# A change to a kernel

A Trainium2 kernel in raw Bass. Each change is traced through the code before it is run; then its result is given, and at the end why.

## The inputs

From the reference program:

~~~python
kernel_name = 'mk_xattn_ffn_d2_seqx_r4_0da4d4'
~~~

The reference program's inputs, by name, type and shape:

~~~text
x: float32 [16, 112, 256]
ctx_1024: float32 [16, 375, 256]
L0_xattn_Wqkv: float32 [256, 768]
L0_xattn_bqkv: float32 [768]
L0_xattn_Wqkv_aux: float32 [256, 768]
L0_xattn_bqkv_aux: float32 [768]
L0_xattn_Wo: float32 [256, 256]
L0_xattn_bo: float32 [256]
L0_xattn_g: float32 [16]
L0_ffn_W1: float32 [8, 256, 512]
L0_ffn_b1: float32 [8, 512]
L0_ffn_W2: float32 [8, 512, 256]
L0_ffn_b2: float32 [8, 256]
L0_ffn_Wr: float32 [256, 8]
L0_ffn_br: float32 [8]
L1_xattn_Wk: float32 [256, 256]
L1_xattn_Wv: float32 [256, 256]
L1_xattn_bv: float32 [256]
L1_xattn_Wq: float32 [256, 256]
L1_xattn_bq: float32 [256]
L1_xattn_Wo: float32 [256, 256]
L1_xattn_bo: float32 [256]
L1_ffn_Wg: float32 [256, 16]
L1_ffn_w1: float32 [16, 256, 1024]
L1_ffn_w2: float32 [16, 1024, 256]
~~~

## The kernel

This version passes the check below. Parts that the changes do not touch are left out, as marked.

~~~python
import math
from contextlib import ExitStack
import concourse.bass as bass
from concourse import mybir
F32 = mybir.dt.float32
BF16 = mybir.dt.bfloat16
I32 = mybir.dt.int32
ALU = mybir.AluOpType
ACT = mybir.ActivationFunctionType
AX = mybir.AxisListType.X
B, T, D = 16, 112, 256
S = 375
H, DH = 16, 16
KC, NC = 125, 3
CHUNKS = ((0, 128), (128, 128), (256, S - 256))
KV = S + T
# ... lines 17 to 20 left out
QK = NT * DH
ROWS = QK + 6
HG = 4
P = 128
E0, F0 = 8, 512
ROW_TILES = B * T // P
TILES = ROW_TILES + E0 - 1
E1, F1 = 16, 1024
C1 = (B * T) // E1
N = B * T
REGION = N + P
ROW0 = D + 1
# ... lines 33 to 44 left out
        self.parity = c % 2
# ... lines 46 to 53 left out
    def count(self, per=1, plus=0):
        const = per * self.c + plus
        assert const > (0 if self.looped() else -1)
        return const if isinstance(self.i, int) else self.i * (self.unroll * per) + const
# ... lines 58 to 69 left out
def steps(engine, step, n, first, last, end, unroll=2):
# ... lines 71 to 85 left out
def program(nc, a, out):
    with ExitStack() as ctx:
        g = Shared()
        g.nc = nc
        def sb(name, shape, dt=F32, where=ctx):
            return where.enter_context(nc.sbuf_tensor(name, shape, dt))
        def sem(name):
            handle = nc.alloc_semaphore(name=name)
            if g.phase_sems is not None:
                g.phase_sems.append(handle)
            return handle
# ... lines 97 to 104 left out
        def dram(name, shape, dt=F32):
            return nc.dram_tensor(name, shape, dt, kind="Internal").ap()
        def keep_busy(to, times):
            for _ in range(times):
                nc.tensor.matmul(to[:, 0:P], g.ident[:, :], g.ident[:, :], start=True, stop=True)
        g.sb, g.sem, g.dram, g.keep_busy = sb, sem, dram, keep_busy
        g.psum = ctx.enter_context(nc.psum_tensor("psum", [P, 8, 512], F32))
        g.bank = [g.psum[:, k, :] for k in range(8)]
        g.xs = sb("xs", [T, B, D])
        g.ident = sb("ident", [P, P])
# ... lines 115 to 118 left out
        g.sorted0 = dram("sorted0", (E0 * REGION + P, ROW0))
        g.made0 = dram("made0", (N, D))
        g.sorted1 = dram("sorted1", (E1 * C1, ROW1))
        g.w_qk = sb("a1_w_qk", [P, 2, D])
        g.w_vo = sb("a1_w_vo", [P, 2, D])
        g.u = sb("a1_u", [P, 2])
        g.row = sb("a1_row", [T, D])
        g.wg = sb("a1_wg", [P, 2, E1])
        g.s_w0 = sem("experts0_loaded")
        g.s_w2 = sem("experts0_down_loaded")
        g.s_qk = sem("qk_loaded")
        g.s_vo = sem("vo_loaded")
        g.s_biases = sem("biases_loaded")
        g.s_b1 = sem("b1_loaded")
        g.s_b2 = sem("b2_loaded")
        g.s_zero = sem("sorted_cleared")
        g.acc = [sb(f"counts{p}", [T, E0], BF16) for p in range(2)]
        g.empty = sb("empty", [P, ROW0])
        g.made_first = g.empty[0:T, 0:D]
        g.s_made = [sem(f"made_loaded{p}") for p in range(2)]
        g.s_rows = [sem(f"rows_loaded{p}") for p in range(2)]
# ... lines 140 to 142 left out
        g.s_ring1 = [sem(f"w1_loaded{k}") for k in range(4)]
        g.s_ring2 = [sem(f"w2_loaded{k}") for k in range(4)]
# ... lines 145 to 150 stand in the diff
        g.x_first = [sb(f"e1_x_in{k}", [C1, ROW1]) for k in range(2)]
        phase(attention1, nc, a, out, g)
        phase(ffn1, nc, a, out, g)
def ffn0_views(g):
    k2 = F0 // P
    late = g.stacks[:, 1:3, :].rearrange("p s n -> p (s n)")
    g.w2 = late[:, 0:E0 * k2 * D].rearrange("p (e k d) -> p e k d", e=E0, k=k2)
    last = g.stacks[:, 0, :]
    at = 0
    def part(words, pattern=None, **sizes):
# ... lines 161 to 165 left out
    g.weights = {n: part(2 * D, "p (k d) -> p k d", k=2) for n in ("Wk", "Wv", "Wq", "Wo")}
    g.b2 = part(E0 * D, "p (e d) -> p e d", e=E0)
    g.b1_rows = part(P)[0:E0 * k2, :]
    g.bq, g.bv = part(2), part(2)
def attention0(nc, a, g_):
    sem, dram, psum, bank, xs, ident, ident16 = g_.sem, g_.dram, g_.psum, g_.bank, g_.xs, g_.ident, g_.ident16
    neg_half, eps = g_.neg_half, g_.eps
    with ExitStack() as phase:
        def sb(name, shape, dt=F32):
            return g_.sb(name, shape, dt, phase)
        taken = 0
        def early(shape, dt=F32):
# ... lines 178 to 186 left out
        w_x = early([P, 2, 3 * D])
        w_aux = early([P, 2, 2 * D])
        wo = sb("wo", [P, 2, D])
        w_p = early([P, 2, 3, 2, P])
# ... lines 191 to 206 left out
        k_rest = early([P, 2, KV])
# ... lines 208 to 222 left out
        mixed = sb("mixed", [P, 2, T])
        sides = normed[0:ROWS, :, :, :].rearrange("t g s d -> t (g s d)").bitcast(BF16)[:, 0:KV]
# ... lines 225 to 237 stand in the diff
        s_mr = [sem(f"max_ready{p}") for p in range(2)]
        block = phase.enter_context(nc.Block())
        @block.sync
        def _(sp):
            def load_context(n):
                rows = a["ctx_1024"][n.at()]
# ... lines 244 to 268 left out
                        sp.sem_inc(s["sp_turns"], 1)
# ... lines 270 to 283 left out
                    sp.sem_inc(s["sp_turns"], 1)
# ... lines 285 to 295 left out
            def load_later(b):
# ... lines 297 to 304 left out
                if b.c == B + 3:
                    sp.wait_ge(s["logits_mm"], 16 * B)
                    for n in ("Wq", "Wk", "Wo", "Wv"):
                        loaded = g_.s_qk if n in ("Wq", "Wk") else g_.s_vo
                        sp.dma_start(g_.weights[n], a["L1_xattn_" + n].rearrange("(k p) d -> p k d", p=P)).then_inc(loaded, 16)
                    for b_, n in ((g_.bq, "L1_xattn_bq"), (g_.bv, "L1_xattn_bv")):
                        for k in range(2):
# ... lines 312 to 317 stand in the diff
                step(b)
                load_later(b)
            unrolled_steps(sp, whole_step)
            for p in range(2):
                sp.wait_ge(s_spill[p], 16 * B // 2)
            sp.wait_ge(g_.s_w0, 16 * E0)
            sp.wait_ge(g_.s_zero, 16)
        @block.gpsimd
        def _(pool):
# ... lines 327 to 351 left out
            def add_c(b):
                pool.wait_ge(s["xn_ready"], b.count(1, 1))
                row = xs[:, b.at(), :].rearrange("t o d -> t (o d)")
                nc.gpsimd.tensor_tensor(row, row, c_wide[:, :], ALU.add).then_inc(s["xc_ready"], 1)
            def step(b):
# ... lines 357 to 364 left out
                if b.real():
                    for k, (rest, parts, need) in enumerate(((q_rest, q_parts, 5), (k_rest, k_parts, 6))):
                        pool.wait_ge(s["rest_done"], b.count(6, need))
                        pool.sem_inc(s["pool_turns"], 1)
                        nc.gpsimd.tensor_copy(parts[b.parity][:, 1, :, :], rest[:, :, :]).then_inc(s["mid_done"], 1)
# ... lines 370 to 375 stand in the diff
            r.scattered_all(pool)
        @block.scalar
        def _(act):
            act.dma_start(w_x[:, :, :], a["L0_xattn_Wqkv"].rearrange("(a p) n -> p a n", p=P)).then_inc(s["w_loaded"], 16)
            act.dma_start(w_aux[:, :, :], a["L0_xattn_Wqkv_aux"][:, D:3 * D].rearrange("(a p) n -> p a n", p=P)).then_inc(s["w_loaded"], 16)
            g_row = a["L0_xattn_g"].rearrange("(o h) -> o h", o=1)
            act.dma_start(g_wide[:, :], g_row.broadcast_to((P, H))).then_inc(s["out_loaded"], 16)
            for o, name in enumerate(("L0_xattn_bqkv", "L0_xattn_bqkv_aux")):
                row = a[name][2 * D:3 * D].rearrange("(o n) -> o n", o=1)
# ... lines 385 to 388 left out
            def load_rest():
# ... lines 390 to 392 left out
                for p in range(3):
                    wide = sides[QK:ROWS, :].rearrange("k (o n) -> k o n", o=1).broadcast_to((ROWS - QK, H, KV))
                    act.dma_start(k_stack[p][QK:ROWS, :, :], wide).then_inc(s["sides_ready"], 16)
            def mixed_out(n, u):
                act.wait_ge(s["mixed_mm"], n.count(2, u + 1))
# ... lines 398 to 403 stand in the diff
            def step(b):
                if (b - 3).real():
# ... lines 406 to 417 left out
                if b.real():
# ... lines 419 to 421 left out
                    nc.scalar.copy(xt[b.parity][:, :, :], bank[0][:, 0:2 * T].rearrange("p (a t) -> p a t", a=2)).then_inc(s["xt_ready"], 1)
                    act.wait_ge(s["ct_mm"], b.count(1, 1))
                    if (b - 2).real():
                        act.wait_ge(s_spill[b.parity], (b - 2).turn(16, 16))
                    for h in range(2):
# ... lines 427 to 432 stand in the diff
                    if (b - 3).real():
                        act.wait_ge(s_mr[(b - 3).parity], (b - 3).turn(16, 16))
                    nc.scalar.copy(mt[:, :], bank[3][0:QK, 256:256 + T // 2].bitcast(BF16)).then_inc(s["mt_ready"], 1)
                    act.wait_ge(s["mt_ready"], n.count(1, 1))
                    act.dma_start(q_stack[n.third][QK:ROWS, :, :], mt[:, :]).then_inc(s_mr[n.parity], 16)
                if (b - 1).real():
# ... lines 439 to 444 left out
                    nc.scalar.copy(v[n.parity][0:last_rows, 2, :, 0:DH],
                                   bank[1][0:last_rows, 0:D].rearrange("p (h d) -> p h d", h=H)).then_inc(s["v_ready"], 1)
                    nc.scalar.copy(v[n.parity][0:T, 3, :, 0:DH],
                                   bank[1][0:T, D:2 * D].rearrange("p (h d) -> p h d", h=H)).then_inc(s["v_ready"], 1)
# ... lines 449 to 454 stand in the diff
                    if not b.looped() and b.c == 0:
# ... lines 456 to 474 left out
        def _(dve):
# ... lines 476 to 481 left out
                dve.sem_inc(s["dve_turns"], 1)
# ... lines 483 to 501 left out
            def gates():
# ... lines 503 to 509 left out
                for o in range(2):
                    row = bv[o].rearrange("t (h d) -> t h d", h=H)
                    wide = gate[0:T, o, :].rearrange("t (h o) -> t h o", o=1).broadcast_to((T, H, DH))
# ... lines 513 to 519 left out
            def normalise(n, u):
# ... lines 521 to 523 left out
                dve.sem_inc(s["dve_turns"], 1)
# ... lines 525 to 527 left out
                nc.vector.tensor_tensor(normed[:, :, :, :].rearrange("t g s (j d) -> t (g s j) d", d=DH), turned[:, :, 0:DH],
                                        inv_sum[u][:, :].rearrange("t (k o) -> t k o", o=1).broadcast_to((T, H, DH)), ALU.mult).then_inc(s["scaled"], 1)
# ... lines 530 to 535 stand in the diff
            def rest_qk(b):
                for h in range(2):
                    for o, (rest, high) in enumerate(((k_rest[:, h, S:KV], k_parts[b.parity][:, 0, h, S:KV]), (q_rest[:, h, :], q_parts[b.parity][:, 0, h, :]))):
                        nc.vector.scalar_tensor_tensor(out=rest, in0=bank[2][:, (2 * h + o) * T:(2 * h + o + 1) * T],
                                                       scalar=bias_t[:, h, 1 - o:2 - o], in1=high,
                                                       op0=ALU.add, op1=ALU.subtract).then_inc(s["rest_done"], 1)
            def step(b):
# ... lines 543 to 588 left out
                if (b - 3).real():
                    n = b - 3
                    dve.wait_ge(s["wo_mm"], n.count(1, 1))
# ... lines 592 to 597 stand in the diff
                    dve.wait_ge(s["c_mm"], 1)
                    nc.vector.tensor_tensor(c_wide[:, :], bank[5][0:T, 0:D], c_wide[:, :], ALU.add).then_inc(s["c_ready"], 1)
            unrolled_steps(dve, step)
        @block.tensor
        def _(pe):
# ... lines 603 to 645 left out
            def logits(n, k):
# ... lines 647 to 652 left out
                for j in range(4):
                    h = 4 * g + j
                    first = h * KV + lo
                    wide = min(P, H * KV - first)
# ... lines 657 to 659 left out
            def values(n, k):
# ... lines 661 to 665 left out
                for j in range(4):
                    h = 4 * g + j
                    col = (2 * (g % 2) + o) * T
# ... lines 669 to 674 stand in the diff
                                               ident[0:keys, 0:keys])
# ... lines 676 to 681 left out
            def step(b):
# ... lines 683 to 786 left out
                if (b - 3).real():
# ... lines 788 to 792 left out
                        last = nc.tensor.matmul(bank[1][0:T, 0:D], mixed[:, h, :], wo[:, h, :], start=(h == 0), stop=(h == 1))
# ... lines 794 to 802 stand in the diff
        return g.sb(f"{tag}_{name}", shape, dt, phase)
    r = Shared()
    r.number = sb("number", [T, B])
    r.down = sb("down", [T, experts])
    r.before = sb("before", [T, T], BF16)
    r.ones = sb("ones", [T, T], BF16)
# ... lines 809 to 814 left out
    r.over = sb("over", [T, 1])
# ... lines 816 to 864 left out
    def count(pe, n):
        pe.wait_ge(s["chosen"], n.count(1, 1))
        if (n - 1).real():
            pe.wait_ge(s["placing"], (n - 1).count(PLACING, 2))
        nc.tensor.matmul(counts, r.before[:, :], r.onehot[:, :], start=True, stop=False)
        nc.tensor.matmul(counts, r.ones[:, :], acc[n.parity][:, :], start=False, stop=True).then_inc(s["counted"], 1)
    def place_rows(dve, n, limit=None):
        dve.wait_ge(s["counted"], n.count(1, 1))
        nc.vector.tensor_tensor(acc[1 - n.parity][:, :], acc[n.parity][:, :], r.onehot[:, :], ALU.add).then_inc(s["placing"], 1)
        nc.vector.tensor_tensor(r.mine[:, :], counts, r.onehot[:, :], ALU.mult).then_inc(s["placing"], 1)
        dve.wait_ge(s["placing"], n.count(PLACING, 2))
        nc.vector.tensor_reduce(r.place[:, :], r.mine[:, :], AX, ALU.add).then_inc(s["placing"], 1)
# ... lines 877 to 879 left out
            nc.vector.tensor_scalar(r.over[:, :], r.place[:, :], float(limit), float(experts * region), ALU.is_ge, ALU.mult).then_inc(s["over"], 1)
# ... lines 881 to 888 left out
        pool.sem_inc(s["pool_turns"], 1)
# ... lines 890 to 895 left out
    r.constants, r.choose, r.count, r.place_rows, r.place_done = constants, choose, count, place_rows, place_done
# ... lines 897 to 902 left out
    def sb(name, shape, dt=F32):
        return g.sb(f"r0_{name}", shape, dt, phase)
# ... lines 905 to 912 left out
    r.rows = [sb(f"rows{p}", [T, ROW0]) for p in range(2)]
    r.xt = sb("xt", [P, 2, T])
    r.own = s
    acc, width = g.acc, ROW0
# ... lines 917 to 922 left out
        dve.sem_inc(s["dve_turns"], 1)
        nc.vector.bn_stats(r.stat[:, :], xs[:, n.at(), :].rearrange("t o d -> t (o d)")).then_inc(s["stats"], 1)
        dve.wait_ge(s["stats"], n.count(1, 1))
        dve.sem_inc(s["dve_turns"], 1)
# ... lines 927 to 959 left out
def ffn0(nc, a, g):
# ... lines 961 to 1108 stand in the diff
            x_in = [tb(f"t0_in{k}", [P, ROW0]) for k in range(4)]
            index = [tb(f"t0_index{k}", [P, 1], I32) for k in range(4)]
            xt2 = [tb(f"t0_xt{p}", [P, 2, P]) for p in range(2)]
            w1_now = [tb(f"t0_w1_{p}", [P, 2, F0]) for p in range(2)]
            hid = [tb(f"t0_hid{p}", [P, K2, P]) for p in range(2)]
# ... lines 1114 to 1120 left out
            with block:
                @block.sync
                def _(sp):
                    def load(j):
                        at = sp.value_load(offset_i[0:1, j.at()], min_val=0, max_val=E0 * REGION)
                        if (j - 4).real():
                            sp.wait_ge(s["x_mm"], (j - 4).count(1, 1))
# ... lines 1128 to 1134 stand in the diff
                        places = g.sorted1[part * P:(part + 1) * P, :].rearrange("p (h n) -> p h n", h=2)
                        empty = g.empty[:, :].rearrange("p (o n) -> p o n", o=1).broadcast_to((P, 2, ROW0))
                        sp.dma_start(places, empty).then_inc(g.s_zero, 16)
# ... lines 1138 to 1151 left out
                def _(pool):
                    def step(j):
                        if j.real():
                            pool.wait_ge(s_in[j.quarter], j.turn(16, 16, 4))
                            pool.sem_inc(s["pool_turns"], 1)
                            if (j - 4).real():
                                pool.wait_ge(s_out[j.parity], (j - 4).turn(16, 16))
                                pool.sem_inc(s["pool_turns"], 1)
                            nc.gpsimd.tensor_copy(index[j.quarter][:, :], x_in[j.quarter][:, D:D + 1]).then_inc(s["index_ready"], 1)
                        if (j - 1).real():
                            n = j - 1
                            pool.wait_ge(s["index_ready"], n.count(1, 1))
                            pool.wait_ge(s["down_copy"], n.count(1, 1))
                            pool.sem_inc(s["pool_turns"], 1)
# ... lines 1166 to 1172 stand in the diff
                @block.scalar
                def _(act):
                    def copy_in(j):
                        act.wait_ge(s["x_mm"], j.count(1, 1))
# ... lines 1177 to 1183 stand in the diff
                            e = act.value_load(owner_i[0:1, j.at()], min_val=0, max_val=E0 - 1)
                            if (j - 2).real():
                                act.wait_ge(s["down"], (j - 2).count(1, 1))
                            for f in range(K2):
# ... lines 1188 to 1196 left out
                def _(dve):
                    def take_weights(j):
                        e = dve.value_load(owner_i[0:1, j.at()], min_val=0, max_val=E0 - 1)
# ... lines 1200 to 1206 stand in the diff
                            take_weights(j + 1)
                        if not j.looped() and j.c == 1:
# ... lines 1209 to 1219 left out
                def _(pe):
                    def transpose_in(j):
                        pe.wait_ge(s_in[j.quarter], j.turn(16, 16, 4))
                        if (j - 2).real():
                            pe.wait_ge(s["x_copy"], (j - 2).count(1, 1))
# ... lines 1225 to 1232 stand in the diff
                            pe.wait_ge(s["w1_taken"], j.count(1, 1))
                            if (j - 2).real():
                                pe.wait_ge(s["hid"], (j - 2).count(K2, K2))
                            for f in range(K2):
# ... lines 1237 to 1243 left out
                        if (j - 1).real():
                            n = j - 1
                            e = pe.value_load(owner_i[0:1, n.at()], min_val=0, max_val=E0 - 1)
                            pe.wait_ge(s["hid"], n.count(K2, K2))
                            if (n - 2).real():
                                pe.wait_ge(s["down_copy"], (n - 2).count(1, 1))
                            for f in range(K2):
                                last = nc.tensor.matmul(bank[6 + n.parity][:, 0:D], hid[n.parity][:, f, :],
# ... lines 1252 to 1258 stand in the diff
        def sb(name, shape, dt=F32):
            return g.sb("a1_" + name, shape, dt, phase)
        def pair(name, shape, dt=F32):
            return [sb(f"{name}{p}", shape, dt) for p in range(2)]
        def psem(name):
            return [g.sem(f"a1_{name}{p}") for p in range(2)]
        made = [g.made_first, sb("made1", [T, D])]
# ... lines 1266 to 1273 left out
        w_qk, w_vo, u, row, wg = g.w_qk, g.w_vo, g.u, g.row, g.wg
        neg_max, total, inverse = pair("neg_max", [T, 1]), pair("total", [T, 1]), pair("inverse", [T, 1])
# ... lines 1276 to 1281 left out
        acc = pair("acc", [T, E1], BF16)
        rows = pair("rows", [T, ROW1])
# ... lines 1284 to 1287 left out
        with block:
# ... lines 1289 to 1296 left out
                        sp.sem_inc(s["sp_turns"], 1)
# ... lines 1298 to 1306 left out
                            sp.sem_inc(s["sp_turns"], 1)
# ... lines 1308 to 1312 left out
                            sp.sem_inc(s["sp_turns"], 1)
# ... lines 1314 to 1316 left out
                        sp.sem_inc(s["sp_turns"], 1)
# ... lines 1318 to 1408 left out
                    dve.sem_inc(s["dve_turns"], 1)
# ... lines 1410 to 1423 left out
                    dve.sem_inc(s["dve_turns"], 1)
# ... lines 1425 to 1450 left out
                        dve.sem_inc(s["dve_turns"], 1)
# ... lines 1452 to 1468 left out
            def _(pe):
                def step(b):
# ... lines 1471 to 1538 left out
                    if (b - 3).real():
# ... lines 1540 to 1545 left out
                        for h in range(2):
                            last = nc.tensor.matmul(bank[7][0:T, n.rows(E1)], xt3[n.parity][:, h, :], minus_wg[:, h, :], start=(h == 0), stop=(h == 1))
# ... lines 1548 to 1554 stand in the diff
        src = a["L1_ffn_w1"][e.at()].rearrange("o (k p) f -> p (o k) f", p=P)
# ... lines 1556 to 1559 left out
def ffn1(nc, a, out, g):
    bank = g.bank
    KF = F1 // P
# ... lines 1563 to 1566 left out
    with ExitStack() as experts:
        def tb(name, shape, dt=F32):
# ... lines 1569 to 1571 left out
        xt, hid, y = tb("xt", [P, 2, C1]), tb("hid", [P, KF, C1]), tb("y", [C1, D])
        block = nc.Block()
        with block:
# ... lines 1575 to 1579 left out
                        sp.sem_inc(s["sp_turns"], 1)
                        sp.wait_ge(s["down_copy"], (e - 4).count(1, 1))
                        sp.sem_inc(s["sp_turns"], 1)
# ... lines 1583 to 1586 left out
                        sp.sem_inc(s["sp_turns"], 1)
# ... lines 1588 to 1590 left out
                        sp.sem_inc(s["sp_turns"], 1)
# ... lines 1592 to 1594 left out
                        sp.sem_inc(s["sp_turns"], 1)
# ... lines 1596 to 1602 left out
                        pool.sem_inc(s["pool_turns"], 1)
                        if (e - 4).real():
                            pool.wait_ge(s_out[e.parity], (e - 4).turn(16, 16))
                            pool.sem_inc(s["pool_turns"], 1)
                        nc.gpsimd.tensor_copy(index[e.quarter][:, :], x_in[e.quarter][:, ROW1 - 1:ROW1]).then_inc(s["index_ready"], 1)
# ... lines 1608 to 1611 left out
                        pool.sem_inc(s["pool_turns"], 1)
# ... lines 1613 to 1635 left out
            def _(dve):
                def step(e):
                    if (e - 2).real():
# ... lines 1639 to 1642 left out
                        rows = x_in[n.quarter]
# ... lines 1644 to 1654 left out
            def _(pe):
                def transpose_in(e):
                    pe.wait_ge(s_in[e.parity], e.turn(16, 16))
                    if (e - 2).real():
                        pe.wait_ge(s["x_copy"], (e - 2).count(1, 1))
# ... lines 1660 to 1666 stand in the diff
                        pe.wait_ge(s["x_copy"], e.count(1, 1))
# ... lines 1668 to 1691 left out
def kernel(**inputs):
# ... lines 1693 to 1697 left out
    for name, value in inputs.items():
        array = np.ascontiguousarray(value)
        arrays[f"in_{name}"] = array
        args[name] = nc.dram_tensor(f"in_{name}", array.shape, mybir.dt.from_np(array.dtype), kind="ExternalInput").ap()
# ... lines 1702 to 1704 left out
~~~

## The check

Each version is built for the chip and then run in the instruction-level simulator with its race detector on. The run must end, and the outputs must be finite and agree with the reference within bounds. A version can fail by a data race, a semaphore race, a deadlock, NaN or inf, wrong values, a read of memory that it has not written, or a refusal by the build. The simulator fills memory that was never written with NaN and refuses most reads of bytes that still belong to an earlier tile.

## Change 1, to the kernel above

~~~diff
--- before.py
+++ after.py
@@ -145,6 +145,9 @@
         with ExitStack() as layer0:
             g.w1 = sb("w1", [P, E0, 2, F0], F32, layer0)
             g.stacks = sb("stacks", [P, 3, STACK], F32, layer0)
+            g.b1 = sb("b1", [P, E0, F0 // P], F32, layer0)
+            g.owner_i = sb("owner_i", [1, TILES], I32, layer0)
+            g.offset_i = sb("offset_i", [1, TILES], I32, layer0)
             ffn0_views(g)
             phase(attention0, nc, a, g)
             phase(ffn0, nc, a, g)
@@ -225,13 +228,32 @@
         bv = [probs[o][0:T, :, :].rearrange("t j q -> t (j q)")[:, 0:D] for o in range(2)]
         bv_mix, bv_t = mixed_rows[:, :, :].rearrange("t u d -> t (u d)"), mixed
         r = router0(nc, g_, phase, bank[4], bank[5])
+        nexts_i = sb("nexts_i", [1, E0], I32)
+        wo_t, bv_wide = w_x[:, :, 0:D], w_aux[:, :, 0:T]
+        def slot(k, n):
+            return w_p[0:1, k // 6, k // 2 % 3, k % 2, 0:n]
+        sizes = dict(tile_no=TILES, edges=ROW_TILES, regions=E0, one_row=E0, taken=E0, tiles_of=E0, tiles_to=E0,
+                     owner=TILES, start=TILES, local=TILES, inside=TILES, offset=TILES)
+        table = {name: slot(k, n) for k, (name, n) in enumerate(sizes.items())}
+        passed = k_rest[0:1, 0, 0:TILES * E0].rearrange("t (j e) -> t j e", e=E0)
+        ends = k_rest[0:1, 1, 0:TILES * E0].rearrange("t (j e) -> t j e", e=E0)
+        over = k_rest[0:1, 0, 2 * P:2 * P + E0 * ROW_TILES].rearrange("t (e r) -> t e r", e=E0)
+        PAD = P + T
+        def pad(engine, experts):
+            engine.wait_ge(s["nexts_ready"], 1)
+            empty = g_.empty[0:PAD // 2, :].rearrange("p (o n) -> p o n", o=1).broadcast_to((PAD // 2, 2, ROW0))
+            for e in experts:
+                at = engine.value_load(nexts_i[0:1, e:e + 1], min_val=0, max_val=E0 * REGION - PAD)
+                places = g_.sorted0[bass.ds(at, PAD), :].rearrange("(o p) n -> p o n", o=2)
+                engine.dma_start(places, empty).then_inc(s["padded"], 16)
         s = {n: sem(n) for n in """consts w_loaded w_made bias_made bias_mm bias_ready x0_loaded x1_loaded x2_loaded x3_loaded x5_loaded bias_loaded out_loaded sides_made sides_ready
             g_limit g_exp gate_step inv_gate_ready bv_mix bv_mm bv_t c_mm c_ready
             ln_stats_ready ln_mv_ready ln_eps_ready ln_rstd_ready xn_ready xc_ready
             xt_mm ct_mm xt_ready ct_ready v01_mm v23_mm v_ready qk_mm ka0_mm ka1_mm
             high_done rest_done mid_done low_done scored max_done msplit mt_mm mt_ready
             logits_mm exp_done pv_done pv_out turned_mm inverted scaled mixed_made mixed_mm mixed_ready wo_mm x1_ready
-            dve_turns pool_turns sp_turns""".split()}
+            dve_turns pool_turns sp_turns
+            table_made totals nexts_ready padded table_step setup_mm setup_copy b1_mm b1_made row_made""".split()}
         s_spill = [sem(f"ct_spilled{p}") for p in range(2)]
         s_ctx = [sem(f"ctx_loaded{p}") for p in range(2)]
         s_stack = [sem(f"stack_ready{p}") for p in range(3)]
@@ -312,6 +334,7 @@
                             sp.dma_start(b_[:, k:k + 1], a[n][k * P:(k + 1) * P].rearrange("(p o) -> p o", o=1)).then_inc(g_.s_biases, 16)
                     sp.dma_start(g_.row[:, :], a["L1_xattn_bo"].rearrange("(o n) -> o n", o=1).broadcast_to((T, D))).then_inc(g_.s_biases, 16)
                     sp.dma_start(g_.wg[:, :, :], a["L1_ffn_Wg"].rearrange("(k p) e -> p k e", p=P)).then_inc(g_.s_biases, 16)
+                    pad(sp, range(3, E0))
                     sp.dma_start(g_.b1_rows, a["L0_ffn_b1"].rearrange("e (f p) -> (e f) p", p=P)).then_inc(g_.s_b1, 16)
                     sp.dma_start(g_.b2, a["L0_ffn_b2"].rearrange("(o e) d -> o e d", o=1).broadcast_to((P, E0, D))).then_inc(g_.s_b2, 16)
             def whole_step(b):
@@ -370,6 +393,13 @@
                         pool.wait_ge(s["mid_done"], b.count(2, k + 1))
                         nc.gpsimd.tensor_tensor(parts[b.parity][:, 2, :, :], rest[:, :, :],
                                                 parts[b.parity][:, 1, :, :], ALU.subtract).then_inc(s["low_done"], 1)
+                if b.c == B + 2:
+                    for name, step_, count in (("tile_no", 1, TILES), ("edges", P, ROW_TILES), ("regions", REGION, E0)):
+                        nc.gpsimd.iota(table[name], [[step_, count]], base=0, channel_multiplier=0,
+                                       allow_small_or_imprecise_dtypes=True).then_inc(s["table_made"], 1)
+                    nc.gpsimd.memset(table["one_row"], 1.0).then_inc(s["table_made"], 1)
+                if b.c == B + 3:
+                    pool.wait_ge(s["padded"], 16 * E0)
                 if (b - 4).real():
                     r.scatter(pool, b - 4, r.rows, g_.sorted0, E0 * REGION)
             unrolled_steps(pool, step)
@@ -398,6 +428,16 @@
                 if (n - 1).real():
                     act.wait_ge(s["wo_mm"], (n - 1).count(1, 1))
                 nc.scalar.copy(mixed[:, u, :], bank[6 + u][:, 0:T]).then_inc(s["mixed_ready"], 1)
+            def setup_copies():
+                act.wait_ge(s["setup_mm"], 2)
+                nc.scalar.copy(wo_t, bank[0][:, :].rearrange("p (k d) -> p k d", k=2)).then_inc(s["setup_copy"], 1)
+                nc.scalar.copy(g_.w_qk[:, :, :], bank[2][:, :].rearrange("p (k d) -> p k d", k=2)).then_inc(s["setup_copy"], 1)
+                act.wait_ge(g_.s_biases, 16 * 6)
+                nc.scalar.copy(bv_wide, g_.bv[:, :].rearrange("p (k o) -> p k o", o=1).broadcast_to((P, 2, T))).then_inc(s["setup_copy"], 1)
+                act.wait_ge(s["setup_mm"], 3)
+                nc.scalar.mul(g_.u[:, :], bank[3][:, 0:2], D ** -0.5).then_inc(s["setup_copy"], 1)
+                act.wait_ge(s["setup_mm"], 4)
+                nc.scalar.copy(g_.w_vo[:, :, :], bank[1][:, :].rearrange("p (k d) -> p k d", k=2)).then_inc(s["setup_copy"], 1)
             def high_k(b, h):
                 nc.scalar.activation(k_parts[b.parity][:, 0, h, 0:S], bank[(0, 3)[h]][:, 0:S], ACT.Identity,
                                      bias=bias_t[:, h, 2:3]).then_inc(s["high_done"], 1)
@@ -427,6 +467,8 @@
                         nc.scalar.copy(ct[b.parity][:, h, :], bank[1 + h][:, 0:S]).then_inc(s["ct_ready"], 1)
                 if (b - 4).real():
                     r.copy_in(act, b - 4)
+                if b.c == B + 3:
+                    setup_copies()
                 if (b - 2).real():
                     n = b - 2
                     act.wait_ge(s["mt_mm"], n.count(1, 1))
@@ -449,6 +491,8 @@
                 if (b - 3).real():
                     mixed_out(b - 3, 0)
                     mixed_out(b - 3, 1)
+                if b.c == B + 2:
+                    pad(act, range(3))
                 if b.real():
                     if (b - 2).real():
                         act.wait_ge(s_stack[(b - 2).third], (b - 2).turn(192, 192, 3))
@@ -530,6 +574,46 @@
                 dve.wait_ge(s["scaled"], n.count(2, u + 1))
                 nc.vector.tensor_tensor(mixed_rows[:, u, :].rearrange("t (g d) -> t g d", g=2), normed[:, :, 0, :], normed[:, :, 1, :],
                                         ALU.add).then_inc(s["mixed_made"], 1)
+            def lay_out():
+                step, vec = s["table_step"], nc.vector
+                def wide(name, rows, to):
+                    pattern = "t (o e) -> t o e" if rows else "t (j o) -> t j o"
+                    return table[name].rearrange(pattern, o=1).broadcast_to(to)
+                dve.wait_ge(s["totals"], 2)
+                vec.tensor_copy(table["taken"], bank[7][0:1, E0:2 * E0]).then_inc(step, 1)
+                dve.wait_ge(step, 1)
+                vec.tensor_tensor(over, wide("taken", False, (1, E0, ROW_TILES)), wide("edges", True, (1, E0, ROW_TILES)),
+                                  ALU.is_gt).then_inc(step, 1)
+                dve.wait_ge(step, 2)
+                vec.tensor_reduce(table["tiles_of"], over, AX, ALU.add).then_inc(step, 1)
+                dve.wait_ge(step, 3)
+                vec.tensor_tensor_scan(table["tiles_to"], table["one_row"], table["tiles_of"], 0.0, ALU.mult, ALU.add).then_inc(step, 1)
+                dve.wait_ge(step, 4)
+                vec.tensor_tensor(passed, wide("tiles_to", True, (1, TILES, E0)), wide("tile_no", False, (1, TILES, E0)),
+                                  ALU.is_le).then_inc(step, 1)
+                dve.wait_ge(step, 5)
+                vec.tensor_reduce(table["owner"], passed, AX, ALU.add).then_inc(step, 1)
+                vec.tensor_tensor(ends, passed, wide("tiles_to", True, (1, TILES, E0)), ALU.mult).then_inc(step, 1)
+                dve.wait_ge(step, 7)
+                vec.tensor_reduce(table["start"], ends, AX, ALU.max).then_inc(step, 1)
+                vec.tensor_scalar(table["inside"], table["owner"], float(E0), float(P), ALU.is_lt, ALU.mult).then_inc(step, 1)
+                vec.tensor_scalar(g_.owner_i[:, :], table["owner"], float(E0 - 1), None, ALU.min).then_inc(step, 1)
+                dve.wait_ge(step, 8)
+                vec.tensor_tensor(table["local"], table["tile_no"], table["start"], ALU.subtract).then_inc(step, 1)
+                dve.wait_ge(step, 11)
+                vec.tensor_tensor(table["local"], table["local"], table["inside"], ALU.mult).then_inc(step, 1)
+                dve.wait_ge(step, 12)
+                vec.scalar_tensor_tensor(out=table["offset"], in0=table["owner"], scalar=float(REGION), in1=table["local"],
+                                         op0=ALU.mult, op1=ALU.add).then_inc(step, 1)
+                dve.wait_ge(step, 13)
+                vec.tensor_copy(g_.offset_i[:, :], table["offset"]).then_inc(step, 1)
+                dve.wait_ge(s["b1_mm"], 1)
+                vec.tensor_copy(g_.b1[:, :, :], bank[0][:, 0:E0 * (F0 // P)].rearrange("p (e f) -> p e f", e=E0)).then_inc(s["b1_made"], 1)
+                dve.wait_ge(s["setup_mm"], 5)
+                vec.tensor_tensor(g_.row[:, :], bank[6][0:T, 0:D], g_.row[:, :], ALU.add).then_inc(s["row_made"], 1)
+                dve.wait_ge(step, 14)
+                dve.wait_ge(s["b1_made"], 1)
+                dve.wait_ge(s["row_made"], 1)
             def rest_k(b, h):
                 nc.vector.scalar_tensor_tensor(out=k_rest[:, h, 0:S], in0=bank[(0, 3)[h]][:, 0:S], scalar=bias_t[:, h, 2:3],
                                                in1=k_parts[b.parity][:, 0, h, 0:S], op0=ALU.add, op1=ALU.subtract).then_inc(s["rest_done"], 1)
@@ -592,6 +676,12 @@
                     dve.wait_ge(s["xc_ready"], n.count(1, 1))
                     row = xs[:, n.at(), :].rearrange("t o d -> t (o d)")
                     nc.vector.tensor_tensor(row, bank[1][0:T, 0:D], row, ALU.add).then_inc(s["x1_ready"], 1)
+                if b.c == B + 2:
+                    dve.wait_ge(s["table_made"], 4)
+                    dve.wait_ge(s["totals"], 1)
+                    nc.vector.tensor_tensor(nexts_i[:, :], bank[7][0:1, 0:E0], table["regions"], ALU.add).then_inc(s["nexts_ready"], 1)
+                if b.c == B + 3:
+                    lay_out()
                 if b.c == 1:
                     gates()
                 if b.c == 2:
@@ -669,6 +759,43 @@
                     last = nc.tensor.matmul(bank[6 + g // 2][32 * j:32 * j + 32, col:col + T], v[n.parity][0:keys, chunk, h, :],
                                             probs[k % 4][0:keys, j, :], start=(c <= 1), stop=(c == 0 or c == 3))
                 last.then_inc(s["pv_done"], 1)
+            def total(n):
+                pe.wait_ge(r.s["placing"], n.count(3, 1))
+                if n.c == B - 1:
+                    pe.wait_ge(s["nexts_ready"], 1)
+                at = (n.c - (B - 2)) * E0
+                nc.tensor.matmul(bank[7][0:1, at:at + E0], r.ones[:, 0:1], g_.acc[1 - n.parity][:, :], start=True, stop=True).then_inc(s["totals"], 1)
+            def product(to, left, right):
+                for m in range(2):
+                    for k in range(2):
+                        last = nc.tensor.matmul(to[:, m * D:(m + 1) * D], left[:, k, m * P:(m + 1) * P], right[:, k, :],
+                                                start=(k == 0), stop=(k == 1))
+                return last
+            def setup_first():
+                weights = g_.weights
+                pe.wait_ge(g_.s_qk, 32)
+                product(bank[2], weights["Wq"], weights["Wk"]).then_inc(s["setup_mm"], 1)
+                pe.wait_ge(g_.s_vo, 32)
+                for k in range(2):
+                    for m in range(2):
+                        last = nc.tensor.transpose(bank[0][:, k * D + m * P:k * D + (m + 1) * P], weights["Wo"][:, m, k * P:(k + 1) * P], ident[:, :])
+                last.then_inc(s["setup_mm"], 1)
+            def setup_rest():
+                weights = g_.weights
+                pe.wait_ge(g_.s_biases, 16 * 6)
+                for m in range(2):
+                    for k in range(2):
+                        last = nc.tensor.matmul(bank[3][:, m:m + 1], weights["Wk"][:, k, m * P:(m + 1) * P], g_.bq[:, k:k + 1],
+                                                start=(k == 0), stop=(k == 1))
+                last.then_inc(s["setup_mm"], 1)
+                pe.wait_ge(s["setup_copy"], 1)
+                product(bank[1], weights["Wv"], wo_t).then_inc(s["setup_mm"], 1)
+                pe.wait_ge(g_.s_b1, 16)
+                nc.tensor.transpose(bank[0][:, 0:E0 * (F0 // P)], g_.b1_rows[:, :], ident[0:E0 * (F0 // P), 0:E0 * (F0 // P)]).then_inc(s["b1_mm"], 1)
+                pe.wait_ge(s["setup_copy"], 3)
+                for k in range(2):
+                    last = nc.tensor.matmul(bank[6][0:T, 0:D], bv_wide[:, k, :], wo_t[:, k, :], start=(k == 0), stop=(k == 1))
+                last.then_inc(s["setup_mm"], 1)
             def turn_context(b, h):
                 for c, (lo, keys) in enumerate(CHUNKS):
                     last = nc.tensor.transpose(bank[1 + h][:, lo:lo + keys], ctx_in[b.parity][0:keys, c, h * P:(h + 1) * P],
@@ -794,9 +921,17 @@
                     last.then_inc(s["wo_mm"], 1)
                 if (b - 4).real() and not b.real():
                     if b.c > B + 2:
-                        g_.keep_busy(bank[2], 2)
+                        g_.keep_busy(bank[6], 4)
                     r.count(pe, b - 4)
-                    g_.keep_busy(bank[2], {B: 4, B + 1: 3, B + 2: 6, B + 3: 6, B + 4: 12}[b.c])
+                    if b.c < B + 2:
+                        g_.keep_busy(bank[2], {B: 4, B + 1: 3}[b.c])
+                    else:
+                        total(b - 4)
+                        if b.c == B + 2:
+                            setup_first()
+                        else:
+                            setup_rest()
+                            g_.keep_busy(bank[5], 4)
             unrolled_steps(pe, step)
 def batch_routing(nc, g, phase, experts, region, tag, scores, scored, counts, acc, expd=None):
     def sb(name, shape, dt=F32):
@@ -961,148 +1096,10 @@
     bank = g.bank
     K2 = F0 // P
     with ExitStack() as phase:
-        def sb(name, shape, dt=F32):
-            return g.sb("f0_" + name, shape, dt, phase)
-        weights, bq, bv, b2, w2, b1_rows = g.weights, g.bq, g.bv, g.b2, g.w2, g.b1_rows
-        wo_t = sb("wo_t", [P, 2, D])
-        bv_wide = sb("bv_wide", [P, 2, T])
-        TABLE = 15
-        SETUP = 5
-        b1 = sb("b1", [P, E0, K2])
-        ones = sb("ones", [T, 1], BF16)
-        tile_no = sb("tile_no", [1, TILES])
-        edges = sb("edges", [1, ROW_TILES])
-        regions = sb("regions", [1, E0])
-        nexts = sb("nexts", [1, E0])
-        nexts_i = sb("nexts_i", [1, E0], I32)
-        taken = sb("taken", [1, E0])
-        over = sb("over", [1, E0, ROW_TILES])
-        one_row = sb("one_row", [1, E0])
-        tiles_of = sb("tiles_of", [1, E0])
-        tiles_to = sb("tiles_to", [1, E0])
-        passed = sb("passed", [1, TILES, E0])
-        ends = sb("ends", [1, TILES, E0])
-        owner = sb("owner", [1, TILES])
-        start = sb("start", [1, TILES])
-        local = sb("local", [1, TILES])
-        inside = sb("inside", [1, TILES])
-        offset = sb("offset", [1, TILES])
-        owner_i = sb("owner_i", [1, TILES], I32)
-        offset_i = sb("offset_i", [1, TILES], I32)
-        s = {n: g.sem("f0_" + n) for n in """b1_mm b1_made setup_mm setup_copy row_made made summed step nexts_ready padded x_mm x_copy w1_taken up hid down down_copy
-            index_ready sp_turns pool_turns""".split()}
+        b1, b2, w2, owner_i, offset_i = g.b1, g.b2, g.w2, g.owner_i, g.offset_i
+        s = {n: g.sem("f0_" + n) for n in "x_mm x_copy w1_taken up hid down down_copy index_ready sp_turns pool_turns".split()}
         s_in = [g.sem(f"f0_tile_loaded{k}") for k in range(4)]
         s_out = [g.sem(f"f0_tile_stored{p}") for p in range(2)]
-        def lay_out_pool(pool):
-            for t, step, n in ((tile_no, 1, TILES), (edges, P, ROW_TILES), (regions, REGION, E0)):
-                nc.gpsimd.iota(t[:, :], [[step, n]], base=0, channel_multiplier=0,
-                               allow_small_or_imprecise_dtypes=True).then_inc(s["made"], 1)
-            nc.gpsimd.memset(one_row[:, :], 1.0).then_inc(s["made"], 1)
-            nc.gpsimd.memset(ones[:, :], 1.0).then_inc(s["made"], 1)
-        def lay_out_pe(pe):
-            g.keep_busy(bank[7], 4)
-            pe.wait_ge(s["made"], 5)
-            nc.tensor.matmul(bank[5][0:1, 0:E0], ones[:, :], g.acc[B % 2][:, :], start=True, stop=True).then_inc(s["summed"], 1)
-            def product(to, left, right):
-                for m in range(2):
-                    for k in range(2):
-                        last = nc.tensor.matmul(to[:, m * D:(m + 1) * D], left[:, k, m * P:(m + 1) * P], right[:, k, :],
-                                                start=(k == 0), stop=(k == 1))
-                return last
-            pe.wait_ge(g.s_qk, 32)
-            product(bank[1], weights["Wq"], weights["Wk"]).then_inc(s["setup_mm"], 1)
-            pe.wait_ge(g.s_vo, 32)
-            for k in range(2):
-                for m in range(2):
-                    last = nc.tensor.transpose(bank[0][:, k * D + m * P:k * D + (m + 1) * P], weights["Wo"][:, m, k * P:(k + 1) * P], g.ident[:, :])
-            last.then_inc(s["setup_mm"], 1)
-            pe.wait_ge(g.s_biases, 16 * 6)
-            for m in range(2):
-                for k in range(2):
-                    last = nc.tensor.matmul(bank[3][:, m:m + 1], weights["Wk"][:, k, m * P:(m + 1) * P], bq[:, k:k + 1],
-                                            start=(k == 0), stop=(k == 1))
-            last.then_inc(s["setup_mm"], 1)
-            pe.wait_ge(s["setup_copy"], 1)
-            product(bank[2], weights["Wv"], wo_t).then_inc(s["setup_mm"], 1)
-            pe.wait_ge(s["setup_copy"], 3)
-            for k in range(2):
-                last = nc.tensor.matmul(bank[4][0:T, 0:D], bv_wide[:, k, :], wo_t[:, k, :], start=(k == 0), stop=(k == 1))
-            last.then_inc(s["setup_mm"], 1)
-            pe.wait_ge(g.s_b1, 16)
-            nc.tensor.transpose(bank[6][:, 0:E0 * K2], b1_rows[:, :], g.ident[0:E0 * K2, 0:E0 * K2]).then_inc(s["b1_mm"], 1)
-            g.keep_busy(bank[7], 8)
-            pe.wait_ge(s["step"], TABLE)
-            pe.wait_ge(s["b1_made"], 1)
-            pe.wait_ge(s["setup_copy"], SETUP)
-            pe.wait_ge(s["row_made"], 1)
-            pe.wait_ge(g.s_w2, 16 * E0)
-        def pad(engine, experts):
-            engine.wait_ge(s["nexts_ready"], 1)
-            for e in experts:
-                at = engine.value_load(nexts_i[0:1, e:e + 1], min_val=0, max_val=E0 * REGION - P)
-                engine.dma_start(g.sorted0[bass.ds(at, P), :], g.empty[:, :]).then_inc(s["padded"], 16)
-        def lay_out_sp(sp):
-            pad(sp, range(0, E0 // 2))
-            sp.wait_ge(s["padded"], 16 * E0)
-            sp.wait_ge(s["step"], TABLE)
-        def lay_out_act(act):
-            pad(act, range(E0 // 2, E0))
-            act.wait_ge(s["setup_mm"], 2)
-            nc.scalar.copy(wo_t[:, :, :], bank[0][:, :].rearrange("p (k d) -> p k d", k=2)).then_inc(s["setup_copy"], 1)
-            nc.scalar.copy(g.w_qk[:, :, :], bank[1][:, :].rearrange("p (k d) -> p k d", k=2)).then_inc(s["setup_copy"], 1)
-            act.wait_ge(g.s_biases, 16 * 6)
-            nc.scalar.copy(bv_wide[:, :, :], bv[:, :].rearrange("p (k o) -> p k o", o=1).broadcast_to((P, 2, T))).then_inc(s["setup_copy"], 1)
-            act.wait_ge(s["setup_mm"], 4)
-            nc.scalar.mul(g.u[:, :], bank[3][:, 0:2], D ** -0.5).then_inc(s["setup_copy"], 1)
-            nc.scalar.copy(g.w_vo[:, :, :], bank[2][:, :].rearrange("p (k d) -> p k d", k=2)).then_inc(s["setup_copy"], 1)
-            act.wait_ge(s["setup_copy"], SETUP)
-            act.wait_ge(s["step"], TABLE)
-            act.wait_ge(s["b1_made"], 1)
-        def lay_out_dve(dve):
-            step = s["step"]
-            vec = nc.vector
-            def wide(t, rows, to):
-                pattern = "t (o e) -> t o e" if rows else "t (j o) -> t j o"
-                return t[:, :].rearrange(pattern, o=1).broadcast_to(to)
-            dve.wait_ge(s["made"], 5)
-            dve.wait_ge(s["summed"], 1)
-            vec.tensor_tensor(nexts[:, :], bank[5][0:1, 0:E0], regions[:, :], ALU.add).then_inc(step, 1)
-            dve.wait_ge(step, 1)
-            vec.tensor_copy(nexts_i[:, :], nexts[:, :]).then_inc(s["nexts_ready"], 1)
-            vec.tensor_copy(taken[:, :], bank[5][0:1, 0:E0]).then_inc(step, 1)
-            dve.wait_ge(step, 2)
-            vec.tensor_tensor(over[:, :, :], wide(taken, False, (1, E0, ROW_TILES)), wide(edges, True, (1, E0, ROW_TILES)),
-                              ALU.is_gt).then_inc(step, 1)
-            dve.wait_ge(step, 3)
-            vec.tensor_reduce(tiles_of[:, :], over[:, :, :], AX, ALU.add).then_inc(step, 1)
-            dve.wait_ge(step, 4)
-            vec.tensor_tensor_scan(tiles_to[:, :], one_row[:, :], tiles_of[:, :], 0.0, ALU.mult, ALU.add).then_inc(step, 1)
-            dve.wait_ge(step, 5)
-            vec.tensor_tensor(passed[:, :, :], wide(tiles_to, True, (1, TILES, E0)), wide(tile_no, False, (1, TILES, E0)),
-                              ALU.is_le).then_inc(step, 1)
-            dve.wait_ge(step, 6)
-            vec.tensor_reduce(owner[:, :], passed[:, :, :], AX, ALU.add).then_inc(step, 1)
-            vec.tensor_tensor(ends[:, :, :], passed[:, :, :], wide(tiles_to, True, (1, TILES, E0)), ALU.mult).then_inc(step, 1)
-            dve.wait_ge(step, 8)
-            vec.tensor_reduce(start[:, :], ends[:, :, :], AX, ALU.max).then_inc(step, 1)
-            vec.tensor_scalar(inside[:, :], owner[:, :], float(E0), float(P), ALU.is_lt, ALU.mult).then_inc(step, 1)
-            vec.tensor_scalar(owner_i[:, :], owner[:, :], float(E0 - 1), None, ALU.min).then_inc(step, 1)
-            dve.wait_ge(step, 9)
-            vec.tensor_tensor(local[:, :], tile_no[:, :], start[:, :], ALU.subtract).then_inc(step, 1)
-            dve.wait_ge(step, 12)
-            vec.tensor_tensor(local[:, :], local[:, :], inside[:, :], ALU.mult).then_inc(step, 1)
-            dve.wait_ge(step, 13)
-            vec.scalar_tensor_tensor(out=offset[:, :], in0=owner[:, :], scalar=float(REGION), in1=local[:, :],
-                                     op0=ALU.mult, op1=ALU.add).then_inc(step, 1)
-            dve.wait_ge(step, 14)
-            vec.tensor_copy(offset_i[:, :], offset[:, :]).then_inc(step, 1)
-            dve.wait_ge(step, 15)
-            dve.wait_ge(s["b1_mm"], 1)
-            vec.tensor_copy(b1[:, :, :], bank[6][:, 0:E0 * K2].rearrange("p (e f) -> p e f", e=E0)).then_inc(s["b1_made"], 1)
-            dve.wait_ge(s["b1_made"], 1)
-            dve.wait_ge(s["setup_mm"], 5)
-            vec.tensor_tensor(g.row[:, :], bank[4][0:T, 0:D], g.row[:, :], ALU.add).then_inc(s["row_made"], 1)
-            dve.wait_ge(s["row_made"], 1)
         with ExitStack() as tiles:
             def tb(name, shape, dt=F32):
                 return g.sb(name, shape, dt, tiles)
@@ -1128,7 +1125,6 @@
                             sp.wait_ge(s["index_ready"], (j - 4).count(1, 1))
                             sp.sem_inc(s["sp_turns"], 1)
                         sp.dma_start(x_in[j.quarter][:, :], g.sorted0[bass.ds(at, P), :]).then_inc(s_in[j.quarter], 16)
-                    lay_out_sp(sp)
                     for c in range(4):
                         load(Item(0, c, TILES))
                     def clear_places(part):
@@ -1166,7 +1162,6 @@
                             pool.indirect_dma_start(out=g.made0, out_offset=bass.IndirectOffsetOnAxis(index[n.quarter][:, 0:1], 0),
                                                     in_=y[n.parity][:, :], in_offset=None, bounds_check=N - 1,
                                                     oob_is_err=False).then_inc(s_out[n.parity], 16)
-                    lay_out_pool(pool)
                     tile_steps(pool, step)
                     pool.wait_ge(s_out[0], 16 * ((TILES + 1) // 2))
                     pool.wait_ge(s_out[1], 16 * (TILES // 2))
@@ -1177,7 +1172,6 @@
                         if (j - 2).real():
                             act.wait_ge(s["up"], (j - 2).count(2, 2))
                         nc.scalar.copy(xt2[j.parity][:, :, :], bank[2 + j.parity][:, 0:2 * P].rearrange("p (k t) -> p k t", k=2)).then_inc(s["x_copy"], 1)
-                    lay_out_act(act)
                     copy_in(Item(0, 0, TILES))
                     def step(j):
                         if j.real():
@@ -1200,7 +1194,6 @@
                         if (j - 2).real():
                             dve.wait_ge(s["up"], (j - 2).count(2, 2))
                         nc.vector.tensor_copy(w1_now[j.parity][:, :, :], g.w1[:, bass.ds(e, 1), :, :].rearrange("p o k f -> p (o k) f")).then_inc(s["w1_taken"], 1)
-                    lay_out_dve(dve)
                     take_weights(Item(0, 0, TILES))
                     def step(j):
                         if (j + 1).real():
@@ -1225,8 +1218,9 @@
                         for h in range(2):
                             last = nc.tensor.transpose(bank[2 + j.parity][:, h * P:(h + 1) * P], x_in[j.quarter][:, h * P:(h + 1) * P], g.ident[:, :])
                         last.then_inc(s["x_mm"], 1)
-                    lay_out_pe(pe)
+                    g.keep_busy(bank[7], 6)
                     transpose_in(Item(0, 0, TILES))
+                    pe.wait_ge(g.s_w2, 16 * E0)
                     def step(j):
                         if j.real():
                             pe.wait_ge(s["x_copy"], j.count(1, 1))
@@ -1252,7 +1246,7 @@
                                                         w2[:, bass.ds(e, 1), f, :].rearrange("p o d -> p (o d)"), start=(f == 0), stop=(f == K2 - 1))
                             last.then_inc(s["down"], 1)
                     tile_steps(pe, step)
-                    g.keep_busy(bank[0], 14)
+                    g.keep_busy(bank[0], 24)
 def attention1(nc, a, out, g):
     bank, xs, ident = g.bank, g.xs, g.ident
     with ExitStack() as phase:
@@ -1548,7 +1542,7 @@
                         last.then_inc(s["logits_mm"], 1)
                 g.keep_busy(bank[0], 10)
                 attention_steps(pe, step)
-                g.keep_busy(bank[0], 14)
+                g.keep_busy(bank[0], 22)
 def load_w(nc, sp, a, g, e, which):
     k = e.quarter
     if which == 1:
@@ -1660,7 +1654,7 @@
                     for h in range(2):
                         last = nc.tensor.transpose(bank[4 + e.parity][:, h * C1:(h + 1) * C1], x_in[e.quarter][:, h * P:(h + 1) * P], g.ident[0:C1, 0:C1])
                     last.then_inc(s["x_mm"], 1)
-                g.keep_busy(bank[0], 8)
+                g.keep_busy(bank[0], 2)
                 transpose_in(Item(0, 0, E1, 4))
                 def step(e):
                     if e.real():
~~~

### Trace

1. Hunks in order.
 - Layer 0: new `g.b1`, `g.owner_i`, `g.offset_i`.
 - attention0 setup: `nexts_i`; a table in `w_p`; `passed`, `ends`, `over` in `k_rest`; `wo_t` in `w_x`; `bv_wide` in `w_aux`; `pad`; nine semaphores.
 - SP: `pad(sp, range(3, E0))` in step B+3.
 - Pool: iotas and memset in B+2, `padded` wait in B+3.
 - Act: `setup_copies` in B+3, `pad(act, range(3))` in B+2.
 - DVE: `nexts_i` in B+2, `lay_out` in B+3.
 - PE: `total`, `setup_first`, `setup_rest`; banks 0, 1, 2, 3, 5, 6, 7.
 - ffn0: the setup is removed and the `s_w2` wait follows the first transpose.
 - `keep_busy` counts change in ffn0, attention1 and ffn1.

2. Totals. In B+2, n.c = 14 and `at` = 0. The matmul reads `acc[1 - 0]`, written by `place_rows` of batch 14 with its first `placing` increment, 3·14+1 = 43. `n.count(3, 1)` equals that if PLACING is 3; the constant is not printed. In B+3, n.c = 15, `at` = 8, `acc[0]`, the same buffer as the removed `g.acc[B % 2]`. The place step of batch 15 writes `acc[0]`, so the read of `acc[1]` is not overwritten. The second total waits on `nexts_ready`, so DVE has left bank 7 first.

3. Does the padding reach far enough and no farther? REGION = 1792+128 = 1920 and PAD = 240. After 15 batches an expert holds at most 1680 rows, and 1680+240 = 1920, the end of its region. Batch 15 adds at most 112 rows and a last tile reads at most 127 past the count, 239 in all. The bound `E0 * REGION - PAD` = 15120 equals 7·1920+1680. Source and destination are both 120 × 2 × 257. Coverage is exact.

4. Can a pad overwrite live rows? Scatters up to batch 14 write below `nexts`, so they are disjoint from it even in flight. Batch 15's scatter does overlap the padding. Pool waits `padded` at 16·8 = 128 in B+3 before it; three pads on Act and five on SP give 128. The full count means all have landed, so the order closes.

5. Table layout. Twelve names fill k = 0..11, giving `w_p[k//6, k//2%3, k%2]`, all distinct; the longest is 21 of 128 words. `passed` is 168 words, and `over` starts at 256 and takes 112, ending at 368 of 487. `ends` has the other half. No overlap.

6. Step counts: taken 1, over 2, tiles_of 3, tiles_to 4, passed 5, owner 6, ends 7, start 8, inside 9, owner_i 10, local 11, local again 12, offset 13, offset_i 14. The waits 1, 2, 3, 4, 5, 7, 8, 11, 12, 13 and 14 each cover the producer. The skill's VectorE page says the DRAIN does not protect a same-engine read after write; these waits do.

7. Who else holds `w_p`, `k_rest`, `w_x`, `w_aux`? All four come from `early`, whose body is left out, while `wo` and `mixed`, needed until B+2, come from `sb`. If `early` carved space that a late weight load fills, the table would collide. The carve and the load lines are not printed, so this stays an unproved risk. Their printed reader, Pool on `k_rest`, stops at `b.real()`. Pool's B+2 writes follow its scatter of batch 13, which depends on PE's `count` in B+1, after PE's step B−1.

8. Setup banks. Bank 2 takes the qk product and bank 0 the Wo transposes in B+2. Bank 0 is rewritten by the b1 transpose only after `setup_copy` 1, the increment on the copy out of bank 0. Bank 1 held the wo output that DVE reads in B+2; `total` in B+3 waits for batch 15's `placing`, issued later on DVE, so `product(bank[1], ...)` is behind that read. `wo_t` is written at `setup_copy` 1 before that product; `bv_wide` at 3 before the bank 6 matmul. Bank 3 holds u, released by `setup_mm` 3. These orders close.

9. Bank 5 in B+3: `keep_busy(bank[5], 4)` ends PE's step. `router0` receives banks 4 and 5, and DVE reads `counts` for `r.mine` with the second `placing` increment, while `total` waited for the first only. Does anything in `setup_rest` wait for the second? `s_biases`, `setup_copy` and `s_b1` come from DMA and Act, not DVE. So if `counts` lies in bank 5, an unordered read against a PE write remains. Which bank holds `counts` is in left-out lines. If it is bank 4, bank 5 has been read by the copy before `count` and is free.

10. Deadlock in B+2. Act's pad waits on `nexts_ready`, which needs PE's `total`, which needs DVE's placing of batch 14. `mixed_out` precedes the pad on Act, so PE's wo matmul is fed; `copy_in` is earlier too. Any Act router work after it is not printed. PE's `setup_first` waits on weights that SP issues before its own pad. DVE's `totals` 1 wait follows its step's wo work. No printed cycle.

11. Loads and waits. `s_biases` gets 2+2+1+1 = 6 loads, matching 96. `g_.row` is updated after `setup_mm` 5, behind PE's biases wait. ffn0's removed `s_w2` wait returns before its first down matmul. `b1`, `owner_i` and `offset_i` are final before the block ends, through DVE's closing waits.

12. Operands: `nexts_i` takes one PSUM and one SBUF input, legal on VectorE. Pool touches SBUF only. New space is about 300 bytes per partition, against larger removed buffers.

13. Weighing. No printed line proves a fault. The riskiest new accesses are the bank 5 filler matmuls against the `counts` read, then the reused `early` buffers. The riskiest ordered one, batch 15's scatter over padding, is closed by `pool.wait_ge(s["padded"], 16 * E0)`. A pass is expected, with a data race as the main alternative.

Verdict before the run: it passes the check (chance of passing: 64 in 100).

### Result

The version failed with a data race.

~~~text
PsumBankConflict: PSUM bank conflict (core 0): PE WRITE(psum) and the earlier DVE READ(psum) both use PSUM bank 5, partitions 0-31, and nothing orders them: the earlier instruction is DVE instruction #822 and engine PE is only synchronized with DVE instructions through #821.
Prior Instruction I-4099 : DVE TensorTensor out=[dt.float32@r0_mine_set:[[8, 112], [1, 8]]] in=[dt.float32@psum_set+2560:[[4096, 112], [1, 8]], dt.bfloat16@r0_onehot_set:[[8, 112], [1, 8]]] op=AluOpType.mult  update:S[r0_placing]++1
Current Instruction I-8348 :  PE Matmult out=[dt.float32@psum_set+2560:[[4096, 128], [1, 128]]] in=[dt.float32@ident_set:[[128, 128], [1, 128]], dt.float32@ident_set:[[128, 128], [1, 128]]] start_tensor_calc=True stop_tensor_calc=True tile_size=(128, 128) tile_position=(0, 0) 
~~~

## Trying a fix

Step 9 of the trace found this: PE's filler, I-8348, comes from `g_.keep_busy(bank[5], 4)`; DVE's read of bank 5, I-4099 or #822, is `r.mine`. PE reached only #821. Bank 2 suits the filler: `setup_copy` 3, already awaited, covers its last reader.

~~~diff
--- before.py
+++ after.py
@@ -932,5 +932,5 @@
                         else:
                             setup_rest()
-                            g_.keep_busy(bank[5], 4)
+                            g_.keep_busy(bank[2], 4)
             unrolled_steps(pe, step)
 def batch_routing(nc, g, phase, experts, region, tag, scores, scored, counts, acc, expd=None):
~~~

In step B+3 the second `setup_copy` increment belongs to the copy of bank 2 into `g_.w_qk`, and `setup_rest` waits for 3 before its last product. The filler therefore follows that read, and no later printed access in this block reads bank 2. No wait or space is added. The remaining risk is a fault the first one hid, such as a live alias of the `early` buffers or a later bank conflict. Chance of passing: 80 in 100.

The patched version passed the check.

The run confirms that bank 2 is a safe target for this filler under the check; the patched version was not run on a chip. The patch cures the fault: the filler that ends this step no longer writes bank 5, the bank that DVE may still be reading. It adds no wait and gives up only the choice of bank 5. A wait for `n.count(3, 2)` on `placing` before the filler would be another place to mend.

## Why change 1 failed

The rule that decides the case is in the Trainium skill's PSUM page: a TensorE write and a VectorE read at once in one bank and quadrant raise `PSUM_COLLISION` and can return wrong data. Before the change the filler after `count` went to bank 2, away from both router banks. A chip would be harmed if the two overlap. The setup work between them makes that unlikely in time, but nothing prevents it (not run).

The trace in hindsight. Step 9 left open which bank is `counts`, and step 13 counted the pair as unproved. The printed evidence leaned to bank 5. The call is `router0(nc, g_, phase, bank[4], bank[5])`, and `batch_routing` takes `scores, scored, counts` in that order. PE's own `count` waits for `(n - 1).count(PLACING, 2)` before it rewrites `counts`, which shows that the first increment does not release that bank.

Step 9's fallback, that bank 5 "has been read by the copy before `count`", rests on no printed line. Step 1's "nine semaphores" is a miscount: the diff adds ten names to the list, from `table_made` to `row_made`. The count changes nothing. The other risk that step 13 ranked, the `early` buffers, is present unchanged in the patched version, so the check did not object to it.

To carry over. When a matmul is sent to another PSUM bank, a filler included, find the last read or write by VectorE and by ScalarE in the quadrants of that bank that it writes. Check that PE is ordered after each of them completes, directly or through another engine. An increment issued before that access does not show that it is over. A wait added for a neighbouring buffer, here `acc`, does not release the bank if its increment comes from an instruction issued before that access.
